# A change to a kernel

A Trainium2 kernel in Tile. Each change is traced through the code before it is run; then its result is given, and at the end why.

## The inputs

From the reference program:

~~~python
kernel_name = 'mk_conv_attn_hybrid_d4_conv_nchw256_0988f4'
~~~

The reference program's inputs, by name, type and shape:

~~~text
x: float32 [2, 256, 32, 32]
L0_conv_ln1_w: float32 [256]
L0_conv_ln1_b: float32 [256]
L0_conv_ln2_w: float32 [256]
L0_conv_ln2_b: float32 [256]
L0_conv_m1_in_w: float32 [256, 1024]
L0_conv_m1_in_b: float32 [1024]
L0_conv_m1_conv_w: float32 [512, 1, 4]
L0_conv_m1_conv_b: float32 [512]
L0_conv_m1_xproj_w: float32 [512, 48]
L0_conv_m1_dt_w: float32 [16, 512]
L0_conv_m1_dt_b: float32 [512]
L0_conv_m1_A_log: float32 [512, 16]
L0_conv_m1_D: float32 [512]
L0_conv_m1_out_w: float32 [512, 256]
L0_conv_m1_out_b: float32 [256]
L0_conv_m2_in_w: float32 [256, 1024]
L0_conv_m2_in_b: float32 [1024]
L0_conv_m2_conv_w: float32 [512, 1, 4]
L0_conv_m2_conv_b: float32 [512]
L0_conv_m2_xproj_w: float32 [512, 48]
L0_conv_m2_dt_w: float32 [16, 512]
L0_conv_m2_dt_b: float32 [512]
L0_conv_m2_A_log: float32 [512, 16]
L0_conv_m2_D: float32 [512]
L0_conv_m2_out_w: float32 [512, 256]
L0_conv_m2_out_b: float32 [256]
L1_conv_w1: float32 [128, 256, 7, 7]
L1_conv_b1: float32 [128]
L1_conv_w2: float32 [49, 128, 1, 1]
L1_conv_b2: float32 [49]
L2_attn_Wq: float32 [256, 256]
L2_attn_Wk: float32 [256, 256]
L2_attn_Wv: float32 [256, 256]
L2_attn_Wm: float32 [256, 256]
L2_attn_W1: float32 [512, 512]
L2_attn_W2: float32 [512, 256]
L2_attn_g1: float32 [256]
L2_attn_b1: float32 [256]
L2_attn_g2: float32 [256]
L2_attn_b2: float32 [256]
L2_ffn_gate_w: float32 [256, 16]
L2_ffn_gate_b: float32 [16]
L2_ffn_w1: float32 [16, 256, 512]
L2_ffn_w2: float32 [16, 256, 512]
L2_ffn_w3: float32 [16, 512, 256]
L3_attn_Wq: float32 [256, 256]
L3_attn_bq: float32 [256]
L3_attn_Wk: float32 [256, 256]
L3_attn_bk: float32 [256]
L3_attn_Wv: float32 [256, 256]
L3_attn_bv: float32 [256]
L3_ffn_gate_w: float32 [256, 16]
L3_ffn_gate_b: float32 [16]
L3_ffn_w1: float32 [16, 256, 512]
L3_ffn_w2: float32 [16, 256, 512]
L3_ffn_w3: float32 [16, 512, 256]
~~~

## The kernel

This version passes the check below. Parts that the changes do not touch are left out, as marked.

~~~python
from contextlib import ExitStack
from itertools import chain, islice
import concourse.bass as bass
import concourse.tile as tile
from concourse import mybir
from concourse.masks import make_identity
from concourse._compat import with_exitstack
F32 = mybir.dt.float32
I32 = mybir.dt.int32
BF16 = mybir.dt.bfloat16
AF = mybir.ActivationFunctionType
ALU = mybir.AluOpType
AX = mybir.AxisListType
PSUM = bass.MemoryType.PSUM
DRAM = bass.MemoryType.DRAM
P = 128
NB = 2
HW = 1024
W = 32
T = NB * HW
C = 256
NCC = C // P
NT = T // P
TC = 512
NCH = T // TC
TPC = TC // P
DI = 512
NDC = DI // P
NS = 16
RANK = 16
XD = RANK + 2 * NS
NTAP = 49
NE = 16
HID = 512
NG = 2 * T // P + NE - 1
NHC = HID // P
HEADS = 8
HD = C // HEADS
# ... lines 39 to 47 left out
NCOLS = _n
_ROWS, _n = {}, 0
for _k, _w in (("m1_out_b", C), ("m2_out_b", C), ("l1_b2", NTAP), ("l2_g2", C), ("l2_b2", C),
               ("l3_bv", C), ("l2_gate_b", NE), ("l3_gate_b", NE)):
    _ROWS[_k] = (_n, _w)
    _n += _w
NROWS = _n
class Net:
    def __init__(self, ctx, tc, cols, rows):
        self.tc, self.nc = tc, tc.nc
        nc = self.nc
        const = ctx.enter_context(tc.tile_pool(name="const", bufs=1))
        self.small = ctx.enter_context(tc.tile_pool(name="small", bufs=4))
        self.cols = const.tile([P, NCOLS], F32, name="cols_sb")
        nc.scalar.dma_start(self.cols, cols)
        self.rows_dram = rows
        self.ident = const.tile([P, P], F32, name="ident")
        make_identity(nc, self.ident)
        self.eps5 = const.tile([P, 1], F32, name="eps5")
        nc.vector.memset(self.eps5, 1e-5)
        self.eps6 = const.tile([P, 1], F32, name="eps6")
        nc.vector.memset(self.eps6, 1e-6)
        self.one = const.tile([P, 1], F32, name="one")
        nc.vector.memset(self.one, 1.0)
        self.minus_one = const.tile([P, 1], F32, name="minus_one")
        nc.vector.memset(self.minus_one, -1.0)
        self.ones_row = const.tile([1, P], F32, name="ones_row")
        nc.vector.memset(self.ones_row, 1.0)
    def first_rows(self, pool, names):
        at, n = _ROWS[names[0]][0], sum(_ROWS[k][1] for k in names)
        rows = pool.tile([1, n], F32, name=f"rows_{names[0]}")
        self.nc.sync.dma_start(rows, self.rows_dram[at : at + n].unsqueeze(0))
        return [rows[:, _ROWS[k][0] - at : _ROWS[k][0] - at + _ROWS[k][1]] for k in names]
    def counters(self, const):
        nc = self.nc
        self.rows = const.tile([P, NROWS], F32, name="rows_sb")
        nc.sync.dma_start(self.rows, self.rows_dram.partition_broadcast(P))
        self.ones = const.tile([P, P], F32, name="ones_sq")
        nc.vector.memset(self.ones, 1.0)
        self.upper = const.tile([P, P], F32, name="upper")
# ... lines 88 to 91 left out
        self.restart = const.tile([P, NE, NT], F32, name="restart")
        nc.vector.memset(self.restart, 1.0)
        nc.vector.memset(self.restart[:, :, 0:1], 0.0)
        self.iota = const.tile([P, P], F32, name="iota")
        self.by128 = const.tile([P, NT], F32, name="by128")
        part = const.tile([P, 1], F32, name="part")
        place = const.tile([P, 2 * NT], F32, name="place_of")
        for out, pattern, base, by in (
            (self.iota, [[1, P]], 0, 0),
            (self.by128, [[P, NT]], 0, 0),
            (part, [[0, 1]], 0, 1),
            (place, [[P, 2 * NT]], -2 * T, 0),
        ):
# ... lines 105 to 108 left out
        self.iota16 = const.tile([P, P], BF16, name="iota16")
        nc.vector.tensor_copy(self.iota16, self.iota)
        self.place16 = const.tile([P, 2 * NT], BF16, name="place16")
        nc.vector.tensor_copy(self.place16, place)
        self.part = part
        self.below = const.tile([P, NE], F32, name="below")
        nc.vector.tensor_scalar_add(self.below, self.iota[:, :NE], float(-NE))
    def col(self, name, i=0, n=1):
        at, w = _COLS[name]
        assert i + n <= w
        return self.cols[:, at + i : at + i + n]
    def row(self, name):
        at, w = _ROWS[name]
        return self.rows[:, at : at + w]
    def rstd(self, out, var):
        self.nc.scalar.activation(out, var, AF.Sqrt, bias=self.eps5)
        self.nc.vector.reciprocal(out, out)
    def norm_rows(self, outs, ins):
        nc, n = self.nc, len(ins)
        mv = self.small.tile([P, n, 2], F32, tag="ln_mv", name="ln_mv")
        for i, a in enumerate(ins):
            st = self.small.tile([P, 6], F32, tag="ln_st", name="ln_st")
            nc.vector.bn_stats(out=st, in_=a)
            nc.vector.bn_aggr(out=mv[:, i, :], in_=st)
        rs = self.small.tile([P, n], F32, tag="ln_rs", name="ln_rs")
        self.rstd(rs, mv[:, :, 1])
        for i, (o, a) in enumerate(zip(outs, ins)):
            nc.vector.tensor_scalar(o, a, mv[:, i, 0:1], rs[:, i : i + 1], ALU.subtract, ALU.mult)
    def transposed(self, pool, tiles, cc, tag):
        ps = pool.tile([P, TC], F32, tag=tag, name=f"{tag}_t")
        for i, a in enumerate(tiles):
            self.nc.tensor.transpose(
                ps[:, i * P : (i + 1) * P], a[:, cc * P : (cc + 1) * P], self.ident
            )
        return ps
class GroupNorm:
    def __init__(self, net, pool, psum, x):
        self.net, self.pool, self.psum, self.x = net, pool, psum, x
        nc = net.nc
        self.grp = pool.tile([P, P], F32, name="gn_grp")
# ... lines 149 to 158 left out
    def image(self, b):
        net, nc, pool, x = self.net, self.net.nc, self.pool, self.x
        n = NCC
        mv = pool.tile([P, n, 2], F32, name=f"gn_mv{b}")
        for cc in range(NCC):
            st = net.small.tile([P, 2, 6], F32, tag="gn_st", name=f"gn_st{b}{cc}")
# ... lines 165 to 167 left out
        ps = self.psum.tile([P, TC], F32, tag="mm", name=f"gn_ps{b}")
        nc.tensor.matmul(ps[:, :n], lhsT=self.grp, rhs=mv[:, :, 0], start=True, stop=True)
        gm = pool.tile([P, n], F32, name=f"gn_gm{b}")
        nc.vector.tensor_copy(gm, ps[:, :n])
        d = pool.tile([P, n], F32, name=f"gn_d{b}")
# ... lines 173 to 175 left out
        ps = self.psum.tile([P, TC], F32, tag="mm", name=f"gn_ps2{b}")
        nc.tensor.matmul(ps[:, :n], lhsT=self.grp, rhs=d, start=True, stop=True)
        rs = pool.tile([P, n], F32, name=f"gn_rs{b}")
# ... lines 179 to 185 left out
class Mamba:
    GATED = 9
    HEAD = 22
    def __init__(self, net, m, pools, xt, x, in_w, out_w, xproj_w, dt_w):
        self.net, self.m, self.xt, self.x = net, m, xt, x
        self.wpool, self.one, self.two, self.scanp, self.dram, self.ps_mm, self.ps_da, self.ps_ht = pools
        self.weights = in_w, out_w, xproj_w, dt_w
        self.chunks = {}
        self.carry = None
    def load(self):
        net, nc, m, wpool = self.net, self.net.nc, self.m, self.wpool
        in_w, out_w, xproj_w, dt_w = self.weights
        self.in_sb = wpool.tile([P, NCC, DI], F32, tag="in_w", name=f"{m}_in_sb")
        nc.sync.dma_start(self.in_sb, in_w[:, :, :DI])
        self.xp_sb = wpool.tile([P, NDC, XD], F32, tag="xproj_w", name=f"{m}_xp_sb")
        nc.sync.dma_start(self.xp_sb, xproj_w)
        self.dt_sb = wpool.tile([RANK, DI], F32, tag="dt_w", name=f"{m}_dt_sb")
        nc.sync.dma_start(self.dt_sb, dt_w)
        self.taps = wpool.tile([P, NDC * 4, P], F32, tag="taps", name=f"{m}_taps")
        for i in range(NDC * 4):
            nc.vector.tensor_scalar_mul(
                self.taps[:, i, :], net.ident, net.col(f"{m}_conv_w", i)
            )
        self.aneg = wpool.tile([P, NDC * NS], F32, tag="aneg", name=f"{m}_aneg", bufs=2)
        nc.scalar.activation(self.aneg, net.col(f"{m}_A_log", 0, NDC * NS), AF.Exp)
        nc.vector.tensor_scalar_mul(self.aneg, self.aneg, -1.0)
        self.state = wpool.tile([P, NS, NDC], F32, tag="state", name=f"{m}_state", bufs=2)
    def load_rest(self):
        net, nc, m, wpool = self.net, self.net.nc, self.m, self.wpool
        in_w, out_w, xproj_w, dt_w = self.weights
        self.gate_sb = wpool.tile([P, NCC, DI], F32, tag="gate_w", name=f"{m}_gate_sb")
        nc.sync.dma_start(self.gate_sb, in_w[:, :, DI:])
        yield
        self.out_sb = wpool.tile([P, NDC, C], F32, tag="out_w", name=f"{m}_out_sb")
        nc.sync.dma_start(self.out_sb, out_w)
        self.skip = wpool.tile([P, NDC, P], F32, tag="skip", name=f"{m}_skip")
        for dc in range(NDC):
            nc.vector.tensor_scalar_mul(self.skip[:, dc, :], net.ident, net.col(f"{m}_D", dc))
        yield
    @staticmethod
    def first(j):
        return j % (HW // TC) == 0
    def front(self, j, alone=False):
        net, nc, m, one, two = self.net, self.net.nc, self.m, self.one, self.two
        eng = nc.vector if alone else nc.gpsimd
        tok = slice(j * TC, (j + 1) * TC)
        pre = one.tile([P, NDC, 3 + TC], F32, tag="pre", name=f"{m}_pre_{j}")
        xs = two.tile([P, NDC, TC], F32, tag="xs", name=f"{m}_xs_{j}", bufs=3)
# ... lines 234 to 237 left out
        for mc in range(NDC):
            ps = self.ps_mm.tile([P, TC], F32, tag="mm", name=f"{m}_in_{j}_{mc}")
# ... lines 240 to 246 left out
        if not self.first(j + 1):
            self.carry = self.wpool.tile(
# ... lines 249 to 251 left out
        for dc in range(NDC):
# ... lines 253 to 265 left out
            ps = self.ps_mm.tile([P, TC], F32, tag="mm", name=f"{m}_conv_{j}_{dc}")
# ... lines 267 to 278 left out
        xd = two.tile([XD, TC], F32, tag="xd", name=f"{m}_xd_{j}")
        ps = self.ps_mm.tile([P, TC], F32, tag="mm", name=f"{m}_xd_ps_{j}")
# ... lines 281 to 288 left out
        bd = self.dram.tile([NS, TC], F32, tag="bd", name=f"{m}_bd_{j}")
        nc.scalar.dma_start(bd, xd[RANK : RANK + NS, :])
        yield
        ct = two.tile([P, TPC, NS], F32, tag="ct", name=f"{m}_ct_{j}")
        ps = self.ps_mm.tile([P, TC], F32, tag="mm", name=f"{m}_ct_ps_{j}")
# ... lines 294 to 301 left out
        delta = two.tile([P, NDC, TC], F32, tag="delta", name=f"{m}_delta_{j}")
        e = one.tile([P, NDC, 3 + TC], F32, tag="pre", name=f"{m}_e_{j}")[:, :, :TC]
        ln = one.tile([P, NDC, TC], F32, tag="gate", name=f"{m}_ln_{j}")
        du = two.tile([P, NDC, TC], F32, tag="du", name=f"{m}_du_{j}")
        for dc in range(NDC):
            ps = self.ps_mm.tile([P, TC], F32, tag="mm", name=f"{m}_dt_{j}_{dc}")
# ... lines 308 to 341 left out
    def scan(self, j, before, between):
        net, nc, m, scanp = self.net, self.net.nc, self.m, self.scanp
        xs, bd, ct, delta, du = self.chunks[j]
        state, first = self.state, self.first(j)
        ya = self.two.tile([P, TPC, DI], F32, tag="ya", name=f"{m}_ya_{j}")
        self.chunks[j] = xs, ya
        G = 2
        half = [P, G, TC]
        def keep(n, hs):
            for g, h in enumerate(hs):
                nc.scalar.copy(state[:, n, g * G : (g + 1) * G], h[:, :, TC - 1])
        def rest(n, hs):
            for i in range(TPC):
                ps = self.ps_ht.tile([P, DI], F32, tag="ht", name=f"{m}_ht_{j}_{n}_{i}")
# ... lines 356 to 370 left out
        for n in range(NS):
            b = scanp.tile([P, TC], F32, tag="b", name=f"{m}_b_{j}_{n}", bufs=4)
            nc.sync.dma_start(b, bd[n].partition_broadcast(P))
            hs = []
            for g in range(NDC // G):
                h = scanp.tile(half, F32, tag="h", name=f"{m}_h_{j}_{n}_{g}", bufs=6)
# ... lines 377 to 380 left out
            for dc in range(NDC):
                da = self.ps_da.tile([P, TC], F32, tag="da", name=f"{m}_da_{j}_{n}_{dc}")
# ... lines 383 to 397 left out
    def back(self, j):
        net, nc, m, xt = self.net, self.net.nc, self.m, self.xt
        y, ya = self.chunks.pop(j)
        tok = slice(j * TC, (j + 1) * TC)
        gate = self.one.tile([P, NDC, TC], F32, tag="gate", name=f"{m}_gate_{j}")
        for dc in range(NDC):
            ps = self.ps_mm.tile([P, TC], F32, tag="mm", name=f"{m}_g_{j}_{dc}")
# ... lines 405 to 415 left out
        for dc in range(NDC):
            ps = self.ps_mm.tile([P, TC], F32, tag="mm", name=f"{m}_y_{j}_{dc}")
# ... lines 418 to 427 left out
        o = self.one.tile([P, TPC, C], F32, tag="o", name=f"{m}_o_{j}")
        found = []
        for i in range(TPC):
            if i % 2 == 0:
                ps = self.ps_mm.tile([P, TC], F32, tag="mm", name=f"{m}_out_{j}_{i}")
# ... lines 433 to 443 left out
        tiles = [o[:, i, :] for i in range(TPC)]
        net.norm_rows(tiles, found)
        yield
        for cc in range(NCC):
            ps = net.transposed(self.ps_mm, tiles, cc, "mm")
            r = self.one.tile([P, TC], F32, tag="r", name=f"{m}_r_{j}_{cc}", bufs=3)
# ... lines 450 to 453 left out
            if self.x is not None:
                x = self.one.tile([P, TC], F32, tag="r", name=f"{m}_x_{j}_{cc}", bufs=3)
# ... lines 456 to 459 left out
def paced(n, parts):
    taken = [0] * len(parts)
    for slot in range(n):
        for i, (steps, many, first, end) in enumerate(parts):
            while taken[i] < many and slot >= first + (end - first) * taken[i] / many:
                next(steps, None)
                taken[i] += 1
        yield
    for steps, *_ in parts:
        for _ in steps:
            pass
def layer0(net, x, x_dram, m1, m2, load_image, aside):
    tc, nc = net.tc, net.nc
    with (
        tc.tile_pool(name="m_w", bufs=1) as wpool,
        tc.tile_pool(name="m_one", bufs=1) as one,
        tc.tile_pool(name="m_two", bufs=2) as two,
        tc.tile_pool(name="m_scan", bufs=2) as scanp,
        tc.tile_pool(name="m_dram", bufs=2, space=DRAM) as dram,
        tc.tile_pool(name="m_mm", bufs=2, space=PSUM) as ps_mm,
        tc.tile_pool(name="m_da", bufs=3, space=PSUM) as ps_da,
        tc.tile_pool(name="m_ht", bufs=3, space=PSUM) as ps_ht,
    ):
        xt = x.rearrange("p c b t -> p c (b t)")
# ... lines 484 to 500 left out
        before, done = iter(()), []
# ... lines 502 to 518 left out
class Taps:
    def __init__(self, net, pool, w1, w2):
        self.net, self.pool, self.w1, self.w2 = net, pool, w1, w2
        nc = net.nc
        self.w2_sb = pool.tile([P, NTAP], F32, tag="w2", name="w2_sb", bufs=1)
        nc.scalar.dma_start(self.w2_sb, w2)
    def make(self, psum, dram):
        net, nc, pool = self.net, self.net.nc, self.pool
        self.made = [dram.tile([P, 14, NTAP], F32, name=f"taps_{u}") for u in range(7)]
        parts = [(u, k) for u in range(7) for k in range(0, 14, 4)]
        loaded = []
        def load():
            u, k = parts[len(loaded)]
            n = min(4, 14 - k)
            w = pool.tile([P, 4, P], F32, tag="w1", name=f"w1_{u}_{k}")
            nc.sync.dma_start(
                w[:, :n, :], self.w1[:, u, k // NCC : (k + n) // NCC].rearrange("p v c o -> p (v c) o")
            )
            loaded.append(w)
        load()
        for i, (u, k) in enumerate(parts):
# ... lines 540 to 542 left out
            if k == 0:
                out = pool.tile([P, 14, NTAP], F32, tag="taps", name=f"taps_sb_{u}", bufs=1)
            n = min(4, 14 - k)
            ps = psum.tile([P, TC], F32, tag="mm", name=f"w1t_{u}_{k}")
            for a in range(n):
                nc.tensor.transpose(ps[:, a * P : (a + 1) * P], w[:, a, :], net.ident)
            wt = pool.tile([P, TC], F32, tag="w1t", name=f"w1ts_{u}_{k}", bufs=1)
            nc.scalar.copy(wt[:, : n * P], ps[:, : n * P])
            yield
            ps = psum.tile([P, TC], F32, tag="mm", name=f"taps_ps_{u}_{k}")
# ... lines 553 to 564 left out
    def load(self, u, pool):
        nc = self.net.nc
        w = pool.tile([P, 14, 2, NTAP], F32, tag="pair", name=f"pair_{u}")
        if u == 3:
            nc.gpsimd.memset(w[:, :, 1, :], 0.0)
        for k in range(2):
            if u + 4 * k < 7:
                nc.sync.dma_start(w[:, :, k, :], self.made[u + 4 * k])
        return w.rearrange("p a k t -> p a (k t)")
def layer1(ctx, net, x, t, taps):
# ... lines 575 to 577 left out
    H = W // 2
    one = ctx.enter_context(tc.tile_pool(name="c_one", bufs=1))
    two = ctx.enter_context(tc.tile_pool(name="c_two", bufs=2))
    with (
        tc.tile_pool(name="c_pair", bufs=4) as pairs,
        tc.tile_pool(name="c_ps", bufs=1, space=PSUM) as ps2,
        tc.tile_pool(name="c_acc", bufs=1, space=PSUM) as ps_acc,
    ):
        ORDER = (3, 0, 1, 2)
        pair = {u: taps.load(u, pairs) for u in ORDER}
        acc = {}
        for k in (0, 1, 2, 10, 11):
            acc[k] = ps_acc.tile([M2, 16, W], F32, tag=f"acc{k}", name=f"acc{k}")
        accs = [(acc[0], acc[1], acc[2][:, 0:6, :]), (acc[10], acc[11], acc[2][:, 8:14, :])]
        w2 = one.tile([P, NTAP], F32, name="w2_again")
        nc.sync.dma_start(w2, taps.w2)
        b2, = net.first_rows(one, ["l1_b2"])
        bias = one.tile([M2, 1], F32, name="bias")
# ... lines 596 to 598 left out
        def convolve(b):
# ... lines 600 to 616 left out
            if b == 0:
                ps = ps2.tile([P, TC], F32, tag="a", name="bias_ps", bufs=2)
# ... lines 619 to 625 left out
            lg[b] = one.tile([M2, 2, 20, 2, H], F32, tag="lg", name=f"lg{b}")
# ... lines 627 to 637 left out
        eye = one.tile([P, H + 6], F32, name="eye")
# ... lines 639 to 642 left out
        ones = one.tile([P, H, 7], F32, name="ones")
        for v in range(7):
            nc.vector.tensor_copy(ones[:, :, v], eye[:, 6 - v : 6 - v + H])
        half = one.tile([P, 2], F32, name="half")
# ... lines 647 to 649 left out
        band = [one.tile([P, 12, 2, H], F32, name=f"band{i}") for i in range(2)]
# ... lines 651 to 653 left out
        def turn(b):
            xk[b] = one.tile([P, per, C], F32, tag="xk", name=f"xk{b}")
            for q in range(per):
                ps = ps2.tile([P, TC], F32, tag="a", name=f"xk_{b}_{q}", bufs=2)
                r = q % 4 * 4
                for cc in range(NCC):
                    xs = two.tile([P, 4, 2, H], F32, tag="xs", name=f"xs_{b}_{q}_{cc}")
# ... lines 661 to 667 left out
        def weigh(b, psum, tag):
            att = one.tile([P, per, NTAP], F32, name=f"att{b}")
            for q in range(per):
                ps = psum.tile([P, TC], F32, tag=tag, name=f"lg_{b}_{q}", bufs=2)
# ... lines 672 to 684 left out
            def diagonals(q):
                bd = band[q % 2]
                a = att[:, q, :].rearrange("p (u v) -> p u v", v=7)
                prod = two.tile([P, 7, H, 7], F32, tag="prod", name=f"prod_{b}_{q}")
# ... lines 689 to 693 left out
                diag = two.tile([P, 7, H], F32, tag="diag", name=f"diag_{b}_{q}")
# ... lines 695 to 704 left out
            for q in range(per):
# ... lines 706 to 710 left out
                ps = psum.tile([P, TC], F32, tag=tag, name=f"bt_{b}_{q}", bufs=2)
                ops = psum.tile([P, TC], F32, tag=tag, name=f"o_{b}_{q}", bufs=2)
# ... lines 713 to 717 left out
                bt = two.tile([P, 3 * P], F32, tag="bt", name=f"bts_{b}_{q}")
# ... lines 719 to 728 left out
        def both(a, b, n):
            for i, _ in enumerate(a):
                if i % n == n - 1:
                    next(b, None)
            for _ in b:
                pass
# ... lines 735 to 737 left out
def softmax_last(net, pool, a, n, w):
    nc = net.nc
    mx = pool.tile([P, n], F32, tag="sm_mx", name="sm_mx")
    nc.vector.tensor_reduce(mx, a, AX.X, ALU.max)
    nc.vector.tensor_sub(a, a, mx.unsqueeze(2).to_broadcast([P, n, w]))
    nc.scalar.activation(a, a, AF.Exp)
    sm = pool.tile([P, n], F32, tag="sm_sm", name="sm_sm")
    nc.vector.tensor_reduce(sm, a, AX.X, ALU.add)
    nc.vector.reciprocal(sm, sm)
    nc.vector.tensor_mul(a, a, sm.unsqueeze(2).to_broadcast([P, n, w]))
def elu1(net, pool, out, ps, tag):
    nc = net.nc
    e = pool.tile([P, out.shape[1]], F32, tag=tag, name=tag)
    nc.vector.tensor_scalar_min(e, ps, 0.0)
    nc.scalar.activation(e, e, AF.Exp)
    nc.vector.scalar_tensor_tensor(out, ps, 0.0, e, ALU.max, ALU.add)
def linear_attention(net, t, weigh, then, wq, wkv, wm, w1, w2):
    tc, nc = net.tc, net.nc
    per = HW // P
    with (
        tc.tile_pool(name="a_one", bufs=1) as one,
        tc.tile_pool(name="a_two", bufs=2) as two,
        tc.tile_pool(name="a_a", bufs=2, space=PSUM) as ps_a,
        tc.tile_pool(name="a_mm", bufs=2, space=PSUM) as ps_mm,
        tc.tile_pool(name="a_c", bufs=2, space=PSUM) as ps_c,
        tc.tile_pool(name="a_kv", bufs=1, space=PSUM) as ps_kv,
    ):
        sb = []
        for name, a in (("wkv", wkv), ("wq", wq), ("wm", wm), ("w1", w1), ("w2", w2)):
            s = one.tile(list(a.shape), F32, name=f"{name}_sb")
# ... lines 768 to 770 left out
        head = one.tile([P, P], F32, name="head")
# ... lines 772 to 774 left out
        zt = one.tile([P, NCC, T], F32, name="zt")
        va = [one.tile([P, NCC, P + 1], F32, name=f"va{i}") for i in range(2)]
# ... lines 777 to 780 left out
        def enter(j):
            z = two.tile(sh, F32, tag="z", name=f"z_{j}")
            tj = t[:, j * TPC : (j + 1) * TPC, :]
            tiles = [z[:, i, :] for i in range(TPC)]
            net.norm_rows(tiles, [tj[:, i, :] for i in range(TPC)])
            for cc in range(NCC):
                ps = net.transposed(ps_mm, tiles, cc, "mm")
                nc.scalar.copy(zt[:, cc, j * TC : (j + 1) * TC], ps)
            nc.gpsimd.tensor_add(tj, tj, z)
            nc.gpsimd.tensor_add(tj, tj, net.row("l2_b2").unsqueeze(1).to_broadcast(sh))
        def reduce(b):
            kv = [ps_kv.tile([P, TC], F32, tag=f"kv{g}", name=f"kv_{b}_{g}") for g in range(NCC)]
            for i in range(per):
                ti = b * per + i
                ps = ps_c.tile([P, TC], F32, tag="c", name=f"kvp_{ti}")
# ... lines 796 to 800 left out
                kk = two.tile([P, C], F32, tag="kk", name=f"kk_{ti}")
# ... lines 802 to 810 left out
            kvd = two.tile([P, NCC, P], F32, tag="kvd", name=f"kvd_{b}")
            ksd = two.tile([P, NCC, P], F32, tag="ksd", name=f"ksd_{b}")
            for g in range(NCC):
                ks = net.small.tile([P, 1], F32, tag="ks", name=f"ks_{b}_{g}")
# ... lines 815 to 817 left out
            ps = ps_mm.tile([P, TC], F32, tag="mm", name=f"kvt_{b}")
            for g in range(NCC):
                nc.tensor.transpose(ps[:, g * P : (g + 1) * P], kvd[:, g, :], net.ident)
            kvt = two.tile([P, NCC, P], F32, tag="kvd", name=f"kvt_{b}")
            nc.scalar.copy(kvt.rearrange("p g c -> p (g c)"), ps[:, : NCC * P])
            ps = ps_mm.tile([P, TC], F32, tag="mm", name=f"kvm_{b}")
            kvm = two.tile([P, NCC, C], F32, tag="kvm", name=f"kvm_{b}")
# ... lines 825 to 831 left out
        def attend(j):
            _, ksd = keys[j * NB // NCH]
            tok = slice(j * TC, (j + 1) * TC)
            msg = two.tile([P, NCC, TC], F32, tag="msg", name=f"msg_{j}")
            for g in range(NCC):
                ps = ps_a.tile([P, TC], F32, tag="a", name=f"q_{j}_{g}")
# ... lines 838 to 842 left out
                qq = two.tile([P, TC], F32, tag="qq", name=f"qq_{j}_{g}")
                elu1(net, two, qq, ps, "eq")
                den = ps_a.tile([P, TC], F32, tag="a", name=f"den_{j}_{g}")
                nc.tensor.matmul(den, lhsT=ksd[:, g, :], rhs=qq, start=True, stop=True)
                zz = two.tile([P, TC], F32, tag="zz", name=f"zz_{j}_{g}")
# ... lines 848 to 851 left out
        def merge(j):
            kvm, _ = keys[j * NB // NCH]
            msg = kept.pop(("msg", j))
            mm = two.tile(sh, F32, tag="mo", name=f"mo_{j}")
            tiles = [mm[:, i, :] for i in range(TPC)]
            for i in range(TPC):
                ps = ps_mm.tile([P, TC], F32, tag="mm", name=f"mg_{j}_{i}")
# ... lines 859 to 865 left out
            ml = two.tile([P, NCC, TC], F32, tag="ml", name=f"ml_{j}")
# ... lines 867 to 873 left out
        def layers(j):
            ml = kept.pop(("ml", j))
            tok = slice(j * TC, (j + 1) * TC)
            hh = two.tile([P, 4, TC], F32, tag="hh", name=f"hh_{j}")
            for mc in range(4):
                ps = ps_c.tile([P, TC], F32, tag="c", name=f"h_{j}_{mc}")
# ... lines 880 to 886 left out
            mo = two.tile(sh, F32, tag="m2", name=f"m2_{j}")
            for i in range(TPC):
                ps = ps_c.tile([P, TC], F32, tag="c", name=f"w2_{j}_{i}")
# ... lines 890 to 896 left out
        def leave(j):
            mo = kept.pop(("mo", j))
            tiles = [mo[:, i, :] for i in range(TPC)]
            net.norm_rows(tiles, tiles)
            tj = t[:, j * TPC : (j + 1) * TPC, :]
            nc.vector.tensor_mul(mo, mo, net.row("l2_g2").unsqueeze(1).to_broadcast(sh))
            nc.vector.tensor_add(tj, tj, mo)
            then(j, ps_mm)
# ... lines 905 to 913 left out
class Scores:
    def __init__(self, net, pool, wqkv):
        self.net, self.pool = net, pool
        self.w = pool.tile([P, 3, NCC, C], F32, name="wqkv_sb", bufs=1)
        net.nc.sync.dma_start(self.w, wqkv)
    def make(self, psum):
        net, nc, pool = self.net, self.net.nc, self.pool
        w = [pool.tile([P, NCC, C], F32, tag=f"w{s}t", name=f"w{s}t", bufs=1) for s in range(2)]
        for s in range(2):
            for ec in range(NCC):
                ps = psum.tile([P, TC], F32, tag="mm", name=f"w{s}t_{ec}")
# ... lines 925 to 931 left out
        self.m = pool.tile([P, NCC, C], F32, name="scores_m", bufs=1)
        self.c = pool.tile([P, NCC], F32, name="scores_c", bufs=1)
        for n in range(NCC):
            at = slice(n * P, (n + 1) * P)
            ps = psum.tile([P, TC], F32, tag="mm", name=f"scores_{n}")
# ... lines 937 to 942 left out
            ps = psum.tile([P, TC], F32, tag="mm", name=f"scores_c_{n}")
# ... lines 944 to 950 left out
def softmax_attention(net, t, combine, then, scores):
# ... lines 952 to 954 left out
    with (
        tc.tile_pool(name="s_one", bufs=1) as one,
        tc.tile_pool(name="s_two", bufs=2) as two,
        tc.tile_pool(name="s_y", bufs=4) as ypool,
        tc.tile_pool(name="s_mm", bufs=4, space=PSUM) as ps_mm,
        tc.tile_pool(name="s_sc", bufs=2, space=PSUM) as ps_sc,
    ):
        zt = one.tile([P, NCC, T], F32, name="zt3")
        qm = one.tile([P, NCC, T], F32, name="qm")
        v = one.tile([P, NT, C], F32, name="v")
        def enter(j):
            combine(j, ypool)
            z = two.tile([P, TPC, C], F32, tag="zj", name=f"zj_{j}")
            tiles = [z[:, i, :] for i in range(TPC)]
            net.norm_rows(tiles, [t[:, j * TPC + i, :] for i in range(TPC)])
            for cc in range(NCC):
                ps = net.transposed(ps_mm, tiles, cc, "mm")
                nc.scalar.copy(zt[:, cc, j * TC : (j + 1) * TC], ps)
        def project(j):
            tok = slice(j * TC, (j + 1) * TC)
            for n in range(NCC):
                ps = ps_mm.tile([P, TC], F32, tag="mm", name=f"q_{j}_{n}")
# ... lines 977 to 984 left out
            for i in range(j * TPC, (j + 1) * TPC):
                ps = ps_mm.tile([P, TC], F32, tag="mm", name=f"v_{i}")
# ... lines 987 to 996 left out
        for i in range(NT):
# ... lines 998 to 1000 left out
            sc = ps_sc.tile([P, HW], F32, tag="sc", name=f"sc_{i}")
# ... lines 1002 to 1010 left out
            mx = net.small.tile([P, 1], F32, tag="mx", name=f"mx_{i}")
            nc.vector.tensor_reduce(mx, sc, AX.X, ALU.max)
            nc.vector.tensor_scalar_mul(mx, mx, -scale)
            pr = two.tile([P, HW], F32, tag="pr", name=f"pr_{i}")
            sm = net.small.tile([P, 1], F32, tag="sm", name=f"sm_{i}")
            nc.scalar.activation(pr, sc, AF.Exp, bias=mx, scale=scale, accum_out=sm)
            nc.vector.reciprocal(sm, sm)
            pt = two.tile([P, per, P], F32, tag="pt", name=f"pt_{i}")
            for half in range(2):
                ps = ps_mm.tile([P, TC], F32, tag="mm", name=f"pt_{i}_{half}")
# ... lines 1021 to 1028 left out
            ps = ps_mm.tile([P, TC], F32, tag="mm", name=f"av_{i}")
# ... lines 1030 to 1039 left out
class Gate:
    def __init__(self, net, layer, t, gate_w, pool, dram):
        self.net, self.layer, self.t, self.pool = net, layer, t, pool
        self.gw = pool.tile([P, NCC, NE], F32, tag="gw", name=f"{layer}_gw")
        net.nc.sync.dma_start(self.gw, gate_w)
        self.zd = dram.tile([T, C], F32, name=f"{layer}_zd")
        self.logits = pool.tile([P, NT, NE], F32, tag="logits", name=f"{layer}_logits")
        self.weight = pool.tile([P, 2, NT], F32, tag="weight", name=f"{layer}_weight")
        self.yd = dram.tile([2 * T, C], F32, name=f"{layer}_yd")
    def chunk(self, j, psum):
        net, nc, layer, pool = self.net, self.net.nc, self.layer, self.pool
        z = pool.tile([P, TPC, C], F32, tag="z", name=f"{layer}_z_{j}")
        tiles = [z[:, i, :] for i in range(TPC)]
# ... lines 1053 to 1056 left out
        zt = pool.tile([P, NCC, TC], F32, tag="gzt", name=f"{layer}_gzt_{j}", bufs=1)
        for cc in range(NCC):
            nc.scalar.copy(zt[:, cc, :], net.transposed(psum, tiles, cc, "mm"))
        ps = psum.tile([P, TC], F32, tag="mm", name=f"{layer}_g_{j}")
# ... lines 1061 to 1071 left out
def combine(net, gate, t, j, pool):
    nc, layer = net.nc, gate.layer
    y = pool.tile([P, 2, TPC, C], F32, tag="yl", name=f"{layer}_yl_{j}")
    for k in range(2):
        at = k * T + j * TC
        nc.sync.dma_start(y[:, k], gate.yd[at : at + TC, :].rearrange("(i p) c -> p i c", p=P))
    for i in range(j * TPC, (j + 1) * TPC):
        for k in range(2):
            nc.vector.scalar_tensor_tensor(
                t[:, i, :], y[:, k, i % TPC, :], gate.weight[:, k, i : i + 1], t[:, i, :],
                ALU.mult, ALU.add,
            )
def route(net, one, ps_mm, pr, weight):
    nc = net.nc
    sh = [P, NT, NE]
    belowb = net.below.unsqueeze(1).to_broadcast(sh)
    hot = [one.tile(sh, F32, name=f"hot{k}") for k in range(2)]
    tmp = one.tile(sh, F32, name="rtmp")
    at = one.tile([P, NT], F32, name="at")
    for k in range(2):
        m = weight[:, k, :]
        nc.vector.tensor_reduce(m, pr, AX.X, ALU.max)
        nc.vector.tensor_tensor(tmp, pr, m.unsqueeze(2).to_broadcast(sh), ALU.is_equal)
        nc.vector.tensor_mul(tmp, tmp, belowb)
        nc.vector.tensor_reduce(at, tmp, AX.X, ALU.min)
        nc.vector.tensor_tensor(hot[k], belowb, at.unsqueeze(2).to_broadcast(sh), ALU.is_equal)
        if k == 0:
            nc.vector.scalar_tensor_tensor(pr, hot[0], -3e38, pr, ALU.mult, ALU.add)
    both = one.tile(sh, F32, name="both")
    nc.vector.tensor_add(both, hot[0], hot[1])
    flat = both.rearrange("p i e -> p (i e)")
    rank = ps_mm.tile([P, TC], F32, tag="mm", name="rank")
    nc.tensor.matmul(rank[:, : NT * NE], lhsT=net.upper, rhs=flat, start=True, stop=True)
    count = ps_mm.tile([P, TC], F32, tag="mm", name="count")
    nc.tensor.matmul(count[:, : NT * NE], lhsT=net.ones, rhs=flat, start=True, stop=True)
    es = [P, NE, NT]
    tot = one.tile(es, F32, name="tot")
    nc.vector.tensor_copy(tot, count[:, : NT * NE].rearrange("p (i e) -> p e i", e=NE))
    cum = one.tile(es, F32, name="cum")
    nc.vector.tensor_tensor_scan(
# ... lines 1112 to 1114 left out
    steps = one.tile(es, F32, name="steps")
# ... lines 1116 to 1119 left out
    groups = one.tile([P, NE], F32, name="groups")
    nc.vector.tensor_reduce(groups, steps, AX.X, ALU.add)
    end = one.tile([P, NE], F32, name="end")
    nc.vector.tensor_tensor_scan(end, net.ones[:, :NE], groups, 0.0, ALU.mult, ALU.add)
    nc.vector.tensor_sub(groups, end, groups)
    nc.vector.tensor_sub(cum, cum, tot)
    nc.vector.scalar_tensor_tensor(
        cum, groups.unsqueeze(2).to_broadcast(es), float(P), cum, ALU.mult, ALU.add
    )
    place = one.tile(sh, F32, name="place")
    nc.vector.tensor_add(
        place, rank[:, : NT * NE].rearrange("p (i e) -> p i e", e=NE),
        cum.rearrange("p e i -> p i e"),
    )
    slot = one.tile([P, 2, NT], F32, name="slot")
    for k in range(2):
        nc.vector.tensor_mul(tmp, hot[k], place)
        nc.vector.tensor_reduce(slot[:, k, :], tmp, AX.X, ALU.add)
    gs = [1, NG, NE]
    behind = one.tile(gs, F32, name="behind")
    nc.vector.tensor_tensor(
        behind, end[0:1, :].unsqueeze(1).to_broadcast(gs),
        net.iota[0:1, :NG].unsqueeze(2).to_broadcast(gs), ALU.is_le,
    )
    ex = one.tile([1, NG], F32, name="ex")
    nc.vector.tensor_reduce(ex, behind, AX.X, ALU.add)
    expert = one.tile([1, NG], I32, name="expert")
    nc.vector.tensor_scalar_min(expert, ex, float(NE - 1))
    n = 2 * NT
    sloti = one.tile([P, n], I32, name="sloti")
    nc.vector.tensor_copy(sloti, slot.rearrange("p k i -> p (k i)"))
    part = one.tile([P, 2, n], I32, name="part")
    nc.vector.tensor_single_scalar(part[:, 1, :], sloti, 7, ALU.arith_shift_right)
    nc.vector.tensor_single_scalar(part[:, 0, :], sloti, P - 1, ALU.bitwise_and)
    part16 = one.tile([P, 2, n], BF16, name="part16")
    nc.vector.tensor_copy(part16, part)
    gr = one.tile([P, n, 2, NG], BF16, name="grouphot")
    ns = [P, n, NG]
    nc.vector.tensor_tensor(
        gr[:, :, 0, :], net.iota16[:, :NG].unsqueeze(1).to_broadcast(ns),
        part16[:, 1, :].unsqueeze(2).to_broadcast(ns), ALU.is_equal,
    )
    nc.vector.tensor_mul(gr[:, :, 1, :], gr[:, :, 0, :], net.place16.unsqueeze(2).to_broadcast(ns))
    nc.scalar.activation(gr[:, :, 0, :], gr[:, :, 0, :], AF.Copy, scale=net.part)
    rows = one.tile([P, n, P], BF16, name="rowhot")
    inv = ps_mm.tile([P, TC], F32, tag="mm", name="inv")
    q = n // 4
    for k in range(n):
# ... lines 1168 to 1172 left out
        nc.tensor.matmul(
            inv[:, : 2 * NG], lhsT=rows[:, k, :], rhs=gr[:, k].rearrange("p a g -> p (a g)"),
            start=(k == 0), stop=(k == n - 1),
        )
    by_row = one.tile([P, NG], F32, name="by_row")
    nc.vector.tensor_scalar_add(by_row, inv[:, :NG], float(2 * T))
    target = one.tile([P, NG], I32, name="target")
    nc.vector.tensor_add(target, by_row, inv[:, NG : 2 * NG])
    source = one.tile([P, NG], I32, name="source")
    nc.vector.tensor_single_scalar(source, target, T - 1, ALU.bitwise_and)
    e = one.tile([P, NT], F32, name="second")
    nc.vector.tensor_sub(e, weight[:, 1, :], weight[:, 0, :])
    nc.scalar.activation(e, e, AF.Exp)
    nc.vector.tensor_scalar_add(weight[:, 0, :], e, 1.0)
    nc.vector.reciprocal(weight[:, 0, :], weight[:, 0, :])
    nc.vector.tensor_mul(weight[:, 1, :], e, weight[:, 0, :])
    return expert, source, target
def experts(net, layer, gate, w_all, aside=lambda psum: ()):
    tc, nc = net.tc, net.nc
    with (
        tc.tile_pool(name=f"{layer}_w", bufs=4) as wpool,
        tc.tile_pool(name=f"{layer}_one", bufs=1) as one,
        tc.tile_pool(name=f"{layer}_two", bufs=2) as two,
        tc.tile_pool(name=f"{layer}_x", bufs=3) as xpool,
        tc.tile_pool(name=f"{layer}_h", bufs=2, space=PSUM) as ps_h,
        tc.tile_pool(name=f"{layer}_o", bufs=1, space=PSUM) as ps_o,
        tc.tile_pool(name=f"{layer}_mm", bufs=2, space=PSUM) as ps_mm,
        tc.tile_pool(name=f"{layer}_xt", bufs=1, space=PSUM) as ps_xt,
    ):
        zd = gate.zd
        yd = gate.yd
        expert, source, target = route(net, one, ps_mm, gate.logits, gate.weight)
        for _ in aside(ps_mm):
            pass
        def load(g):
            x = xpool.tile([P, C], F32, tag="x", name=f"x_{g}")
            nc.gpsimd.indirect_dma_start(
                out=x, out_offset=None, in_=zd[:, :],
                in_offset=bass.IndirectOffsetOnAxis(ap=source[:, g : g + 1], axis=0),
                bounds_check=T - 1, oob_is_err=False,
            )
            e = nc.sync.value_load(expert[0:1, g : g + 1], min_val=0, max_val=NE - 1)
            w = wpool.tile([P, 12, 256], F32, tag="we", name=f"we_{g}")
            nc.sync.dma_start(w, w_all[bass.ds(e, 1)].rearrange("o p s c -> p (o s) c"))
            return x, w
        def turned(g, x):
            ps = ps_xt.tile([P, TC], F32, tag="xt", name=f"xt_{g}")
            for cc in range(NCC):
                nc.tensor.transpose(
                    ps[:, cc * P : (cc + 1) * P], x[:, cc * P : (cc + 1) * P], net.ident
                )
            xt = two.tile([P, NCC * P], F32, tag="xt", name=f"xts_{g}")
            nc.vector.tensor_copy(xt, ps[:, : NCC * P])
            return xt
        def up(g, xt, w):
            w12 = w[:, 0:8, :].rearrange("p (s k h) c -> p s k (h c)", s=2, k=NCC)
            h = []
            for s in range(2):
                ps = ps_h.tile([P, TC], F32, tag=f"h{s}", name=f"h{s}_{g}")
                for kc in range(NCC):
                    nc.tensor.matmul(
                        ps, lhsT=xt[:, kc * P : (kc + 1) * P], rhs=w12[:, s, kc, :],
                        start=(kc == 0), stop=(kc == NCC - 1),
                    )
                h.append(ps)
            hid = two.tile([P, HID], F32, tag="hid", name=f"hid_{g}")
            nc.scalar.activation(hid, h[0], AF.Silu)
            nc.vector.tensor_mul(hid, hid, h[1])
            return hid
        def hidden(g, hid):
            ps = ps_mm.tile([P, TC], F32, tag="mm", name=f"ht_{g}")
            for mc in range(NHC):
                nc.tensor.transpose(
                    ps[:, mc * P : (mc + 1) * P], hid[:, mc * P : (mc + 1) * P], net.ident
                )
            ht = two.tile([P, HID], F32, tag="ht", name=f"hts_{g}")
            nc.scalar.copy(ht, ps)
            return ht
        def down(g, ht, w):
            ps = ps_o.tile([P, TC], F32, tag="o", name=f"o_{g}")
            for mc in range(NHC):
                nc.tensor.matmul(
                    ps[:, :C], lhsT=ht[:, mc * P : (mc + 1) * P], rhs=w[:, 8 + mc, :],
                    start=(mc == 0), stop=(mc == NHC - 1),
                )
            y = xpool.tile([P, C], F32, tag="y", name=f"y_{g}", bufs=5)
            nc.vector.tensor_copy(y, ps[:, :C])
            nc.gpsimd.indirect_dma_start(
                out=yd[:, :], out_offset=bass.IndirectOffsetOnAxis(ap=target[:, g : g + 1], axis=0),
                in_=y, in_offset=None, bounds_check=2 * T - 1, oob_is_err=False,
            )
        loaded = [load(0), load(1)]
        xt, hid = turned(0, loaded[0][0]), None
        for g in range(NG + 1):
            if g + 2 < NG:
                loaded.append(load(g + 2))
            ht = hidden(g - 1, hid) if g else None
            if g < NG:
                hid = up(g, xt, loaded[g][1])
                if g + 1 < NG:
                    xt = turned(g + 1, loaded[g + 1][0])
            if g:
                down(g - 1, ht, loaded[g - 1][1])
@with_exitstack
def conv_attn_hybrid(ctx: ExitStack, tc: tile.TileContext, a: dict, out: bass.AP):
    nc = tc.nc
    net = Net(ctx, tc, a["cols"], a["rows"])
    main = ctx.enter_context(tc.tile_pool(name="main", bufs=1))
    x = main.tile([P, NCC, NB, HW], F32, name="x")
    conv_dram = ctx.enter_context(tc.tile_pool(name="conv_dram", bufs=1, space=DRAM))
    with tc.tile_pool(name="conv_w", bufs=2) as convw:
        def load_x(b):
            for cc in range(NCC):
                nc.sync.dma_start(x[:, cc, b, :], a["x"][b, cc])
        load_x(0)
        taps = Taps(net, convw, a["l1_w1"], a["l1_w2"])
        layer0(
            net, x, a["x"],
            [a[f"m1_{k}"] for k in ("in_w", "out_w", "xproj_w", "dt_w")],
            [a[f"m2_{k}"] for k in ("in_w", "out_w", "xproj_w", "dt_w")],
            lambda: load_x(1), lambda psum: taps.make(psum, conv_dram),
        )
    tokens = ctx.enter_context(tc.tile_pool(name="tokens", bufs=1))
    t = tokens.tile([P, NT, C], F32, name="t")
    with (
        tc.tile_pool(name="counters", bufs=1) as counters,
        tc.tile_pool(name="gate", bufs=2) as gpool,
        tc.tile_pool(name="gate_dram", bufs=1, space=DRAM) as gdram,
    ):
        with ExitStack() as first:
            weigh = layer1(first, net, x, t, taps)
            net.counters(counters)
            gates = [Gate(net, n, t, a[f"{n}_gate_w"], gpool, gdram) for n in ("l2", "l3")]
            linear_attention(
                net, t, weigh, gates[0].chunk,
                *[a[f"l2_{k}"] for k in ("wq", "wkv", "wm", "w1", "w2")]
            )
        with tc.tile_pool(name="scores", bufs=1) as spool:
            scores = Scores(net, spool, a["l3_wqkv"])
            experts(net, "l2", gates[0], a["l2_experts"], scores.make)
            softmax_attention(
                net, t, lambda j, pool: combine(net, gates[0], t, j, pool), gates[1].chunk,
                scores,
            )
        experts(net, "l3", gates[1], a["l3_experts"])
        with (
            tc.tile_pool(name="f_sb", bufs=2) as sb,
            tc.tile_pool(name="f_ps", bufs=4, space=PSUM) as ps_f,
        ):
            for b in range(NB):
                o = [sb.tile([P, HW], F32, tag=f"o{cc}", name=f"out_{b}_{cc}") for cc in range(NCC)]
                for a in range(2):
                    combine(net, gates[1], t, 2 * b + a, sb)
                    for cc in range(NCC):
                        tiles = [t[:, (2 * b + a) * TPC + i, :] for i in range(TPC)]
                        ps = net.transposed(ps_f, tiles, cc, "mm")
                        to = o[cc].rearrange("p (r a h c) -> p a r c h", a=2, h=W // 2, c=2)
                        nc.scalar.copy(
                            to[:, a], ps.rearrange("p (r c h) -> p r c h", c=2, h=W // 2)
                        )
                        if a:
                            nc.sync.dma_start(out[b, cc], o[cc])
def _layout(i):
    import numpy as np
    def chunks(w):
        return w.reshape(-1, P, w.shape[1]).transpose(1, 0, 2)
    def columns(v):
        return v.reshape(-1, P, v[0].size).transpose(1, 0, 2).reshape(P, -1)
    a, cols, rows = {"x": i["x"].reshape(NB, NCC, P, HW)}, {}, {}
    for m, ln in (("m1", "ln1"), ("m2", "ln2")):
        s = slice(None, None, -1 if m == "m2" else 1)
        g = {k: i[f"L0_conv_{m}_{k}"] for k in (
            "in_w", "in_b", "conv_w", "conv_b", "xproj_w", "dt_w", "dt_b", "A_log", "D",
# ... lines 1346 to 1380 left out
def kernel(**inputs):
# ... lines 1382 to 1388 left out
    for name, v in _layout({k: _np.asarray(v) for k, v in inputs.items()}).items():
        arrays[f"in_{name}_dram"] = v
        args[name] = nc.dram_tensor(
            f"in_{name}_dram", v.shape, _mybir.dt.from_np(v.dtype), kind="ExternalInput"
        ).ap()
    out = nc.dram_tensor("out_dram", (NB, NCC, P, HW), F32, kind="ExternalOutput").ap()
# ... lines 1395 to 1399 left out
~~~

## The check

Each version is built for the chip and then run in the instruction-level simulator with its race detector on. The run must end, and the outputs must be finite and agree with the reference within bounds. A version can fail by a data race, a semaphore race, a deadlock, NaN or inf, wrong values, a read of memory that it has not written, or a refusal by the build. The simulator fills memory that was never written with NaN and refuses most reads of bytes that still belong to an earlier tile. Tile gives a tile its slot at its first write; tiles of one tag take their slots in the order in which the code first writes them, while other ready work may be reordered; a deadlock over slots is found when the kernel is built.

## Change 1, to the kernel above

~~~diff
--- before.py
+++ after.py
@@ -33,6 +33,8 @@
 NE = 16
 HID = 512
 NG = 2 * T // P + NE - 1
+SOME = 38
+PART = 3
 NHC = HID // P
 HEADS = 8
 HD = C // HEADS
@@ -1145,6 +1147,8 @@
     nc.vector.tensor_reduce(ex, behind, AX.X, ALU.add)
     expert = one.tile([1, NG], I32, name="expert")
     nc.vector.tensor_scalar_min(expert, ex, float(NE - 1))
+    used = one.tile([1, 1], I32, name="used")
+    nc.vector.tensor_copy(used, end[0:1, NE - 1 : NE])
     n = 2 * NT
     sloti = one.tile([P, n], I32, name="sloti")
     nc.vector.tensor_copy(sloti, slot.rearrange("p k i -> p (k i)"))
@@ -1186,7 +1190,7 @@
     nc.vector.tensor_scalar_add(weight[:, 0, :], e, 1.0)
     nc.vector.reciprocal(weight[:, 0, :], weight[:, 0, :])
     nc.vector.tensor_mul(weight[:, 1, :], e, weight[:, 0, :])
-    return expert, source, target
+    return expert, used, source, target
 def experts(net, layer, gate, w_all, aside=lambda psum: ()):
     tc, nc = net.tc, net.nc
     with (
@@ -1201,7 +1205,7 @@
     ):
         zd = gate.zd
         yd = gate.yd
-        expert, source, target = route(net, one, ps_mm, gate.logits, gate.weight)
+        expert, used, source, target = route(net, one, ps_mm, gate.logits, gate.weight)
         for _ in aside(ps_mm):
             pass
         def load(g):
@@ -1261,18 +1265,25 @@
                 out=yd[:, :], out_offset=bass.IndirectOffsetOnAxis(ap=target[:, g : g + 1], axis=0),
                 in_=y, in_offset=None, bounds_check=2 * T - 1, oob_is_err=False,
             )
-        loaded = [load(0), load(1)]
-        xt, hid = turned(0, loaded[0][0]), None
-        for g in range(NG + 1):
-            if g + 2 < NG:
-                loaded.append(load(g + 2))
-            ht = hidden(g - 1, hid) if g else None
-            if g < NG:
-                hid = up(g, xt, loaded[g][1])
-                if g + 1 < NG:
-                    xt = turned(g + 1, loaded[g + 1][0])
-            if g:
-                down(g - 1, ht, loaded[g - 1][1])
+        def run(first, end, loaded):
+            more = min(end + PART, NG)
+            xt, hid = turned(first, loaded[first][0]), None
+            for g in range(first, end + 1):
+                if g < end and g + PART - 1 < more:
+                    loaded[g + PART - 1] = load(g + PART - 1)
+                ht = hidden(g - 1, hid) if g > first else None
+                if g < end:
+                    hid = up(g, xt, loaded[g][1])
+                    if g + 1 < end:
+                        xt = turned(g + 1, loaded[g + 1][0])
+                if g > first:
+                    down(g - 1, ht, loaded[g - 1][1])
+        loaded = {g: load(g) for g in range(PART - 1)}
+        run(0, SOME, loaded)
+        n = nc.values_load(used[0:1, 0:1], min_val=0, max_val=NG)
+        for g in range(SOME, NG, PART):
+            with tc.If(n > g):
+                run(g, min(g + PART, NG), loaded)
 @with_exitstack
 def conv_attn_hybrid(ctx: ExitStack, tc: tile.TileContext, a: dict, out: bass.AP):
     nc = tc.nc
~~~

### Trace

1. The hunks in order.
- `SOME = 38`, `PART = 3`: new constants. `NG = 2*2048//128 + 16 - 1 = 47`.
- `used`: a new [1, 1] I32 tile in pool `one`, copied on VectorE from `end[0:1, NE - 1 : NE]`.
- `route` returns `used`, and `experts` unpacks it.
- The group loop becomes `run(first, end, loaded)`, with `loaded` a dict. Groups 0..37 run unconditionally. `n` is loaded into registers from `used`. Three `tc.If(n > g)` blocks follow, g = 38, 41, 44. Tags touched: `we` (4 slots), `x` (3), `y` (5), `xt`, `hid`, `ht` (2 each), and PSUM tags `h0`, `h1`, `o`, `mm`, `xt`.

2. Is `used` written before it is read, and what does it hold? `tensor_tensor_scan(end, net.ones[:, :NE], groups, 0.0, ALU.mult, ALU.add)` writes `end` as the running sum of groups per expert. Column 15 is the total number of groups. The next line, `tensor_sub(groups, end, groups)`, only reads `end`. The copy starts at partition 0 and turns a whole fp32 number into I32, the conversion `sloti` also needs; both operands are SBUF. With 4096 assignments the total lies between 32 and 47, inside `max_val=NG`. The lines that fill `steps` are left out. Groups with index ≥ `n` hold no tokens, so skipping them drops no row of `yd`.

3. `run(0, 38)` by hand. `more = min(41, 47) = 41`. `loaded` starts as {0, 1}.
- g=0: 2 < 41, load(2); up(0); turned(1).
- g=1: load(3); hidden(0); up(1); turned(2); down(0).
- g=20: load(22); hidden(19); up(20); turned(21); down(19).
- g=36: load(38); up(36); turned(37); down(35).
- g=37: 39 < 41, load(39); hidden(36); up(37); 38 < 38 is false, so no turned; down(36).
- g=38: `g < end` is false, no load and no up; hidden(37); down(37).

Loads 38 and 39 are issued outside any conditional block, and their only readers are inside `If(n > 38)`.

4. The three blocks by hand.
- `run(38, 41)`, `more = 44`: turned(38); g=38 load(40); g=39 load(41); g=40 load(42); g=41 only hidden(40) and down(40). It reads groups 38, 39, 40.
- `run(41, 44)`, `more = 47`: turned(41); loads 43, 44, 45; reads groups 41, 42, 43.
- `run(44, 47)`, `more = 47`: turned(44); g=44 load(46); g=45 gives 47 < 47, false; reads groups 44, 45, 46.

Every key of `loaded` exists when it is looked up. Each group 0..46 gets one up and one down. The columns `source[:, g : g + 1]` and `expert[0:1, g : g + 1]` stay at or below 46. The indices close.

5. Do the data agree along each runtime path? `x_41`, `we_41`, `x_42`, `we_42` are written in block 38 and read in block 41; `x_44`, `we_44`, `x_45`, `we_45` are written in block 41 and read in block 44. `n > 41` implies `n > 38`, and `n > 44` implies `n > 41`. A reading block therefore never runs without its writing block. `xt`, `hid` and `ht` are remade inside each `run`, since `hid` restarts at `None` and `turned(first, …)` opens it. No read of unwritten bytes follows from the conditions themselves.

6. Slots of `we`, 4 of them, in trace order. At g in `run(0, 38)`, load(g+2) needs a slot while `we` g-1, g and g+1 are live: four in all. Load(g+2) reuses the slot of g-2, freed by down(g-2) one trip earlier. On entry to block 38 the live tiles are 38 and 39, and 37 is done before the block.
- load(40) and load(41) take the two slots freed outside the block.
- load(42), at g=40, comes with 39, 40, 41 live. It needs the slot of `we_38`, last read by down(38) at g=39 inside the same block.

So `we_42` depends on the release of a tile that was allocated outside the block and last read inside it.

7. Slots of `x`, 3 of them. On entry to block 38, `x_38` and `x_39` are live and one slot is free.
- load(40) takes the free slot.
- load(41), at g=39, needs the slot of `x_38`, read by turned(38) at the block's start.
- load(42) needs the slot of `x_39`, read by turned(39) at g=38.

In straight-line order the count of 3 suffices. It suffices only if the release of `x_38` takes effect inside the block.

8. Can it? A Tile `If` block is scheduled as one discrete unit, and nothing outside it interleaves with what is inside. A tile's release depends on all its accessors. `x_38` has its writer, the gather in load(38), outside the block and its reader inside, so its lifetime spans the block boundary. The release has two possible places.
- After the block. The block as a whole is then the last accessor of `x_38` and `x_39`. Inside, `x_40`, `x_41`, `x_42` are first written in that order with one free slot. `x_41` and `x_42` are not read until block 41, so they free nothing. `x_41` could take the slot of `x_40` after turned(40) at g=39. `x_42` then has no slot: 38 and 39 are held until the block ends, 41 until block 41. The block cannot end without load(42). That is a cycle over slots, with 4 tiles wanted and 3 slots.
- Inside the block. The release is then skipped when `n ≤ 38`, and the slot handover exists on one path only. The same holds for `x_41`, allocated in block 38 and released in block 41, which may not run.

The Trainium skill does not say which placement applies. Treating the block as a unit leads to the first.

9. The same count for `we` with release after the block. 38 and 39 are held, 40 and 41 take the two free slots. `we_42` can reuse the slot of `we_40` after down(40), which needs nothing from load(42) as data. The SP queue would hold that DMA until then, and it still completes. `we` survives at 4 slots; `x` is the tag that runs out.

10. Remaining places. `nc.values_load` supplies `n` for the branch and reads `used` after its VectorE write, a dependency Tile tracks. `combine` reads `yd` after the pools of `experts` close; the scatters inside the blocks come earlier in trace order on the same DRAM tile. A DMA increments its semaphore only if it is issued, so DMAs in skipped blocks make a semaphore fault possible at the joins; no printed line shows one. SBUF grows by one small tile and PSUM is unchanged.

11. Weighing. Indices, values and the implied conditions close (steps 2 to 5). The open fault is the tiles that live across block boundaries. With block 38 as one unit, `x_38`, `x_39`, `x_41`, `x_42` must all hold a slot at its end, against `bufs=3`. This does not depend on the data or the schedule, and it is met at build time, ahead of any run-time race. A refusal of cross-block tiles by the builder ranks second, and a pass needs releases inside the block. The forecast is a deadlock over the `x` slots in the first conditional block, found at build.

Verdict before the run: it deadlocks (chance of passing: 33 in 100).

### Result

The version deadlocked.

~~~text
DeadlockException: Deadlock detected!
Tile x_42_12135 (needed by I-12138, InstDMACopy from kernel.py::1213) is waiting for a slot of tag 'x' of pool 'l2_x' (bufs=3); all of that tag's slots are held by x_38_11936, x_39_11982, x_41_12089.
If the tiles on a line above must be live at the same time, raise bufs= for their tag or give some of them another tag.
  line 1406, in kernel: with _tile.TileContext(nc) as tc:
~~~

## Trying a fix

Step 8 found this: `x_38` and `x_39` keep their slots until `If(n > 38)` ends, `x_41` waits for the next block, so `x_42` has none of `bufs=3`. One repair is to supply a fourth slot; `x_40` leaves its own after `turned(40)`, and block 41 repeats the count.

~~~diff
--- before.py
+++ after.py
@@ -1198,5 +1198,5 @@
         tc.tile_pool(name=f"{layer}_one", bufs=1) as one,
         tc.tile_pool(name=f"{layer}_two", bufs=2) as two,
-        tc.tile_pool(name=f"{layer}_x", bufs=3) as xpool,
+        tc.tile_pool(name=f"{layer}_x", bufs=4) as xpool,
         tc.tile_pool(name=f"{layer}_h", bufs=2, space=PSUM) as ps_h,
         tc.tile_pool(name=f"{layer}_o", bufs=1, space=PSUM) as ps_o,
~~~

With four slots, 38, 39, 40 and 41 fit, and 42 takes the slot of 40; both experts calls gain this. SBUF grows by 1 KiB per partition per call, and `y` keeps its own 5. The main risk is `we`: `we_42` must wait for `down(40)`, written later in the block, a reordering that `x_41` taking the slot of `x_40` already needed. Waits across skipped blocks remain a smaller, untested risk. Chance of passing: 77 in 100.

The patched version passed the check.

The run confirms that a fourth `x` slot lets the build finish and the check pass, in both `experts` calls; the patched version was not run on a chip. The patch cures the fault. It keeps the skipped groups and the loads across blocks and gives up 1 KiB of SBUF per partition. Tag `we` held at 4 slots, so the risk named in the forecast did not come true. No other printed line needs mending.

## Why change 1 failed

The deciding rule comes from the set of holders in the message: a tile written before a `tc.If` block keeps its slot through that block, even when its last read stands early inside. A tile written and read inside can hand its slot on there. Before the change the loop had no `If`, so each `x` tile was released after its `turned`, and 3 slots were enough.

On a chip. The build stops while the instructions are being ordered, so no program exists and nothing reaches a chip.

The trace in hindsight. Step 8 decided it. Choosing its first placement was a guess from the block being one unit; the message confirms it and rules out the release of `x_38` and `x_39` inside the block.

Step 6 is false in "It needs the slot of `we_38`": that slot and the one of `we_39` stay held through the block, so the one that can free is that of `we_40`, as step 9 has it. The last sentence of step 6 falls with it: `we_42` depends on the release of a tile written and last read inside the block. Step 7 errs in the same way: load(41) does not need the slot of `x_38`, since `x_41` took the one that `x_40` gave up, and the slot of `x_39` never comes free for load(42).

The patched version bears out step 9: `we` kept 4 slots and the build went through. Step 2 rested on the left-out lines filling `steps`. The semaphore doubt of step 10 did not show in the patched version, which keeps DMAs inside the blocks.

To carry over. When a prefetching loop is split into `tc.If` blocks, count per tag the tiles written before a block and read inside it as held for the whole block. Add the others that are written inside and read after it: `bufs` must be at least the sum, and a tile both written and last read inside needs a slot more where it must be live together with all of those. Here the sum is 4 and 4 slots were enough, because `x_40` can hand its slot to `x_42`.
